# Broadcasting the sampled row maxima on chip: PE spread and ACT copy in place of the DRAM round trip, with a shorter lead time

A Trainium2 kernel in Tile, reviewed for correctness before it was run.

## The reference

~~~python
import numpy as np
import jax
import jax.numpy as jnp
def _softmax(x, axis=-1):
    return jax.nn.softmax(x, axis=axis)
def _gelu(x):
    return jax.nn.gelu(x, approximate=True)
def _silu(x):
    return jax.nn.silu(x)
def _sigmoid(x):
    return jax.nn.sigmoid(x)
def _layernorm(x, axis=-1, eps=1e-05):
    m = jnp.mean(x, axis=axis, keepdims=True)
    v = jnp.var(x, axis=axis, keepdims=True)
    return (x - m) / jnp.sqrt(v + eps)
def _scatter_add(tgt, idx, src, axis=0):
    return tgt.at[idx].add(src)
def _segment_sum(src, seg, n):
    return jax.ops.segment_sum(src, seg, n)
kernel_name = 'mk_xattn_seq_d1_seqx_r2_996935'
def setup_inputs(seed: int=0):
    np.random.seed(seed)
    _w = jnp.asarray
    def _rec_inputs():
        import jax
        import jax.numpy as jnp
        _rk = jax.random.key(seed)
        x = 7.22e-05 + 1 * jax.random.normal(jax.random.fold_in(_rk, 1), (1, 4096, 512), jnp.float32)
        _lenS = 4096 - jax.random.randint(jax.random.fold_in(_rk, 7), (1,), 0, max(1, 4096 // 4) + 1, jnp.int32)
        _lenS2 = 3202 - jax.random.randint(jax.random.fold_in(_rk, 8), (1,), 0, max(1, 3202 // 4) + 1, jnp.int32)
        _ctx_1024P = jax.random.normal(jax.random.fold_in(_rk, 11), (1, 16, 512), jnp.float32)
        _ctx_1024c = jax.random.dirichlet(jax.random.fold_in(_rk, 511), 0.3 * jnp.ones((16,), jnp.float32), (1, 3202))
        _ctx_1024t = jnp.einsum('bsk,bkd->bsd', _ctx_1024c, _ctx_1024P)
        _ctx_1024t = _ctx_1024t * jax.lax.rsqrt(jnp.mean(jnp.square(_ctx_1024t)) + 1e-12) * 0.953939
        ctx_1024 = 4.13588e-05 + 0.999923 * (_ctx_1024t + 0.3 * jax.random.normal(jax.random.fold_in(_rk, 611), (1, 3202, 512), jnp.float32))
        itok_BxS2_4_31999 = jax.random.randint(jax.random.fold_in(_rk, 12), (1, 3202), 4, 16000, jnp.int32)
        _ctxb_2048x64P = jax.random.normal(jax.random.fold_in(_rk, 13), (1, 16, 64), jnp.float32)
        _ctxb_2048x64c = jax.random.dirichlet(jax.random.fold_in(_rk, 513), 0.3 * jnp.ones((16,), jnp.float32), (1, 3202))
        _ctxb_2048x64t = jnp.einsum('bsk,bkd->bsd', _ctxb_2048x64c, _ctxb_2048x64P)
        _ctxb_2048x64t = _ctxb_2048x64t * jax.lax.rsqrt(jnp.mean(jnp.square(_ctxb_2048x64t)) + 1e-12) * 0.953939
        ctxb_2048x64 = 0.50053 + 0.288505 * (_ctxb_2048x64t + 0.3 * jax.random.normal(jax.random.fold_in(_rk, 613), (1, 3202, 64), jnp.float32))
        return (x, ctx_1024, itok_BxS2_4_31999, ctxb_2048x64)
    x, ctx_1024, itok_BxS2_4_31999, ctxb_2048x64 = _rec_inputs()
    def _L0_xattn_setup():
        import jax, jax.numpy as jnp
        import numpy as np
        BATCH, T, H, S, P, NH = (4, 1024, 512, 64, 64, 8)
        HD = H // NH
        def _layernorm(x, g, b):
            mu = jnp.mean(x, axis=-1, keepdims=True)
            var = jnp.mean((x - mu) ** 2, axis=-1, keepdims=True)
            return (x - mu) * jax.lax.rsqrt(var + 1e-05) * g + b
        def _mha(q_in, kv_in, W_qkv, b_qkv, W_o, b_o):
            Wq, Wk, Wv = jnp.split(W_qkv, 3, axis=0)
            bq, bk, bv = jnp.split(b_qkv, 3, axis=0)
            def heads(x, W, b):
                y = x @ W.T + b
                return y.reshape(y.shape[0], y.shape[1], NH, HD).transpose(0, 2, 1, 3)
            q, k, v = (heads(q_in, Wq, bq), heads(kv_in, Wk, bk), heads(kv_in, Wv, bv))
            scores = jnp.einsum('bhqd,bhkd->bhqk', q, k) * (1.0 / np.sqrt(HD))
            attn = jax.nn.softmax(scores, axis=-1)
            out = jnp.einsum('bhqk,bhkd->bhqd', attn, v)
            out = out.transpose(0, 2, 1, 3).reshape(q_in.shape)
            return out @ W_o.T + b_o
        key = jax.random.key(seed)
        ks = jax.random.split(key, 16)
        sH = 1.0 / np.sqrt(H)
        d = {}
        d['builder_state'] = jax.random.normal(ks[0], (BATCH, T, H), jnp.float32)
        d['base_state'] = jax.random.normal(ks[1], (BATCH, T, H), jnp.float32)
        d['input_ids'] = jax.random.randint(ks[2], (BATCH, T), 0, 16000)
        d['program_probs'] = jax.random.uniform(ks[3], (BATCH, T, P), jnp.float32)
        d['A'] = jax.random.normal(ks[4], (S, S), jnp.float32) * (0.5 / np.sqrt(S))
        d['Bmat'] = jax.random.normal(ks[5], (H, S), jnp.float32) * sH
        d['Cmat'] = jax.random.normal(ks[6], (S, H), jnp.float32) * (1.0 / np.sqrt(S))
        d['W_in'] = jax.random.normal(ks[7], (H, H), jnp.float32) * sH
        d['b_in'] = jnp.zeros((H,), jnp.float32)
        d['W_qkv'] = jax.random.normal(ks[8], (3 * H, H), jnp.float32) * sH
        d['b_qkv'] = jnp.zeros((3 * H,), jnp.float32)
        d['W_o'] = jax.random.normal(ks[9], (H, H), jnp.float32) * sH
        d['b_o'] = jnp.zeros((H,), jnp.float32)
        d['W_prog'] = jax.random.normal(ks[10], (H, P), jnp.float32) * (1.0 / np.sqrt(P))
        d['b_prog'] = jnp.zeros((H,), jnp.float32)
        d['g1'] = jnp.ones((H,), jnp.float32)
        d['beta1'] = jnp.zeros((H,), jnp.float32)
        d['g2'] = jnp.ones((H,), jnp.float32)
        d['beta2'] = jnp.zeros((H,), jnp.float32)
        return d
    _L0_xattn_all = _L0_xattn_setup()
    _L0_xattn_in = {k: v for k, v in _L0_xattn_all.items() if k in ('A', 'Bmat', 'Cmat', 'W_in', 'b_in', 'W_qkv', 'b_qkv', 'W_o', 'b_o', 'W_prog', 'b_prog', 'g1', 'beta1', 'g2', 'beta2')}
    del _L0_xattn_all
    return {'x': x, 'ctx_1024': ctx_1024, 'itok_BxS2_4_31999': itok_BxS2_4_31999, 'ctxb_2048x64': ctxb_2048x64, 'L0_xattn_A': _L0_xattn_in['A'], 'L0_xattn_Bmat': _L0_xattn_in['Bmat'], 'L0_xattn_Cmat': _L0_xattn_in['Cmat'], 'L0_xattn_W_in': _L0_xattn_in['W_in'], 'L0_xattn_b_in': _L0_xattn_in['b_in'], 'L0_xattn_W_qkv': _L0_xattn_in['W_qkv'], 'L0_xattn_b_qkv': _L0_xattn_in['b_qkv'], 'L0_xattn_W_o': _L0_xattn_in['W_o'], 'L0_xattn_b_o': _L0_xattn_in['b_o'], 'L0_xattn_W_prog': _L0_xattn_in['W_prog'], 'L0_xattn_b_prog': _L0_xattn_in['b_prog'], 'L0_xattn_g1': _L0_xattn_in['g1'], 'L0_xattn_beta1': _L0_xattn_in['beta1'], 'L0_xattn_g2': _L0_xattn_in['g2'], 'L0_xattn_beta2': _L0_xattn_in['beta2']}
def reference(x, ctx_1024, itok_BxS2_4_31999, ctxb_2048x64, L0_xattn_A, L0_xattn_Bmat, L0_xattn_Cmat, L0_xattn_W_in, L0_xattn_b_in, L0_xattn_W_qkv, L0_xattn_b_qkv, L0_xattn_W_o, L0_xattn_b_o, L0_xattn_W_prog, L0_xattn_b_prog, L0_xattn_g1, L0_xattn_beta1, L0_xattn_g2, L0_xattn_beta2):
    import jax
    import jax.numpy as jnp
    def _L0_xattn_ref(builder_state, base_state, input_ids, program_probs, A, Bmat, Cmat, W_in, b_in, W_qkv, b_qkv, W_o, b_o, W_prog, b_prog, g1, beta1, g2, beta2):
        import jax, jax.numpy as jnp
        import numpy as np
        BATCH, T, H, S, P, NH = (4, 1024, 512, 64, 64, 8)
        HD = H // NH
        def _layernorm(x, g, b):
            mu = jnp.mean(x, axis=-1, keepdims=True)
            var = jnp.mean((x - mu) ** 2, axis=-1, keepdims=True)
            return (x - mu) * jax.lax.rsqrt(var + 1e-05) * g + b
        def _mha(q_in, kv_in, W_qkv, b_qkv, W_o, b_o):
            Wq, Wk, Wv = jnp.split(W_qkv, 3, axis=0)
            bq, bk, bv = jnp.split(b_qkv, 3, axis=0)
            def heads(x, W, b):
                y = x @ W.T + b
                return y.reshape(y.shape[0], y.shape[1], NH, HD).transpose(0, 2, 1, 3)
            q, k, v = (heads(q_in, Wq, bq), heads(kv_in, Wk, bk), heads(kv_in, Wv, bv))
            scores = jnp.einsum('bhqd,bhkd->bhqk', q, k) * (1.0 / np.sqrt(HD))
            attn = jax.nn.softmax(scores, axis=-1)
            out = jnp.einsum('bhqk,bhkd->bhqd', attn, v)
            out = out.transpose(0, 2, 1, 3).reshape(q_in.shape)
            return out @ W_o.T + b_o
        residual = builder_state
        x = _layernorm(builder_state, g1, beta1)
        base_n = _layernorm(base_state, g1, beta1)
        x = residual + _mha(x, base_n, W_qkv, b_qkv, W_o, b_o)
        residual = x
        xn = _layernorm(x, g2, beta2)
        U = (xn @ W_in.T + b_in) @ Bmat
        def step(s, u_t):
            s = jax.nn.silu(s @ A.T) + u_t
            return (s, s)
        _, states = jax.lax.scan(step, jnp.zeros((builder_state.shape[0], S), U.dtype), U.transpose(1, 0, 2))
        ssm_out = jnp.einsum('tbs,sh->bth', states, Cmat)
        x = residual + ssm_out
        mod = program_probs.mean(axis=1) @ W_prog.T + b_prog
        return x + mod[:, None, :]
    x = _L0_xattn_ref(x, ctx_1024, itok_BxS2_4_31999, ctxb_2048x64, L0_xattn_A, L0_xattn_Bmat, L0_xattn_Cmat, L0_xattn_W_in, L0_xattn_b_in, L0_xattn_W_qkv, L0_xattn_b_qkv, L0_xattn_W_o, L0_xattn_b_o, L0_xattn_W_prog, L0_xattn_b_prog, L0_xattn_g1, L0_xattn_beta1, L0_xattn_g2, L0_xattn_beta2)
    return x
_drawn_inputs = setup_inputs
def setup_inputs(seed=0):
    import zlib
    import numpy as np
    out = dict(_drawn_inputs(seed))
    spreads = {'L0_xattn_b_in': (0.0, 0.1),
     'L0_xattn_b_qkv': (0.0, 0.1),
     'L0_xattn_b_o': (0.0, 0.1),
     'L0_xattn_b_prog': (0.0, 0.1),
     'L0_xattn_g1': (1.0, 0.2),
     'L0_xattn_beta1': (0.0, 0.1),
     'L0_xattn_g2': (1.0, 0.2),
     'L0_xattn_beta2': (0.0, 0.1)}
    factors = {}
    for name, (base, spread) in spreads.items():
        noise = np.random.default_rng([zlib.crc32(name.encode()), seed]).standard_normal(out[name].shape)
        drawn = base * np.exp(spread * noise) if base else spread * noise
        out[name] = jnp.asarray(drawn.astype(out[name].dtype))
    for name, factor in factors.items():
        out[name] = (out[name] * factor).astype(out[name].dtype)
    return out
~~~

## The kernel before

This version passed the check below.

Parts that the change does not touch are left out, as marked.

~~~python
import heapq
from contextlib import ExitStack
from functools import partial
import concourse.bass as bass
import concourse.tile as tile
from concourse import mybir
from concourse.masks import make_identity
from concourse._compat import with_exitstack
F32 = mybir.dt.float32
BF16 = mybir.dt.bfloat16
I32 = mybir.dt.int32
AF = mybir.ActivationFunctionType
ALU = mybir.AluOpType
AX = mybir.AxisListType
PSUM = bass.MemoryType.PSUM
DRAM = bass.MemoryType.DRAM
T, S2, H, NH, HD, NS = 4096, 3202, 512, 8, 64, 64
P = 128
NC = H // P
NCH = 26
CK = 124
NDC = NCH // 2
GC = 4
QB = 512
NQB = T // QB
NT = QB // P
QU = QB // 2
LAG = 2
EPS = 1e-5
L = 16
LT = 8
PRE = 2 * LT
NCK = T // L // 2
NP = 20
TOL = 2.0**-21
RISE = 2.0**30
STEP = 2150
QSTEP, RSTEP = 12 * STEP, 12 * STEP
# ... lines 39 to 42 left out
class Plan:
    LATE = {"PE": 110, "DVE": 130, "ACT": 110, "POOL": 100, "SP": 3000}
    ENTER, LEAVE = 110, 147
    KEEP, ALONE = 0, 1000
    SHIFT = {}
# ... lines 48 to 63 left out
    def order(self):
# ... lines 65 to 83 left out
        while len(out) < len(pieces):
            for e in self.LATE:
# ... lines 86 to 88 left out
                for p in ready[e]:
                    if fits(p):
                        due = p["due"]
                        if e == "PE" and p["kind"] is None:
                            if last is None:
                                due -= self.KEEP
# ... lines 95 to 102 left out
                cost = p["cost"]
                if e == "PE":
                    if p["kind"] != last:
                        cost += self.LEAVE if p["kind"] else self.ENTER
# ... lines 107 to 141 left out
    b_qkv: bass.AP,
    wo_t: bass.AP,
    b_o: bass.AP,
    wprog_t: bass.AP,
    b_prog: bass.AP,
    g1: bass.AP,
    beta1: bass.AP,
    g2: bass.AP,
    beta2: bass.AP,
    out: bass.AP,
):
    nc = tc.nc
    dram = ctx.enter_context(tc.tile_pool(name="dram", bufs=1, space=DRAM))
    x1d = dram.tile([T, H], F32, name="x1d")
    kd = dram.tile([NC, NDC, P, 2 * CK], F32, name="kd")
    vd = dram.tile([NC, NDC, CK, 2, P], F32, name="vd")
    const = ctx.enter_context(tc.tile_pool(name="const", bufs=1))
    u = const.tile([P, L, NCK], F32, name="u")
    END = NCK - QU // L
    nc.gpsimd.memset(u[NS:, :, END:], 0.0)
    ident = const.tile([P, P], F32, name="ident")
    make_identity(nc, ident)
    ones = const.tile([P, HD], F32, name="ones")
    nc.vector.memset(ones, 1.0)
    neg_half = const.tile([P, 1], F32, name="neg_half")
    nc.gpsimd.memset(neg_half, -0.5)
    g1s = const.tile([P, NC], F32, name="g1s")
    be1s = const.tile([P, NC], F32, name="be1s")
    g2s = const.tile([P, NC], F32, name="g2s")
    be2s = const.tile([P, NC], F32, name="be2s")
    bqkv = const.tile([P, 3 * NC], F32, name="bqkv")
    wc = const.tile([P, NC, NS], F32, name="wc")
    bu = const.tile([P, 1], F32, name="bu")
    bu2 = const.tile([P, 1], F32, name="bu2")
    rowb = const.tile([P, H], F32, name="rowb")
    modb = const.tile([P, H], F32, name="modb")
    rises = const.tile([P, 4 * NC * NQB], F32, name="rises")
    a_t = const.tile([P, P], F32, name="a_t")
    nc.vector.memset(a_t, 0.0)
    actx = ctx.enter_context(ExitStack())
    kv = actx.enter_context(tc.tile_pool(name="kv", bufs=1))
    wq = kv.tile([P, NC, H], F32, name="wq")
    wo = kv.tile([P, NC, H], F32, name="wo")
    ln = actx.enter_context(tc.tile_pool(name="ln", bufs=2))
    def stats(xt, n, name, pool=None):
        pool = pool or ln
        st = pool.tile([P, nc.vector.BN_STATS_DIM], F32, tag="st", name=f"st_{name}")
        nc.vector.bn_stats(st[:n], xt[:n])
        mv = pool.tile([P, nc.vector.BN_AGGR_DIM], F32, tag="mv", name=f"mv_{name}")
        nc.vector.bn_aggr(mv[:n], st[:n])
        return mv
    def factors(mv, n, name, pool=None):
        pool = pool or ln
        ve = pool.tile([P, 1], F32, tag="ve", name=f"ve_{name}")
        nc.gpsimd.tensor_scalar(ve[:n], mv[:n, 1:2], EPS, None, ALU.add)
        rstd = pool.tile([P, 1], F32, tag="rstd", name=f"rstd_{name}")
        nc.gpsimd.tensor_tensor(rstd[:n], ve[:n], neg_half[:n], ALU.pow)
        nmr = pool.tile([P, 1], F32, tag="nmr", name=f"nmr_{name}")
        nc.gpsimd.tensor_scalar(
            nmr[:n], mv[:n, 0:1], rstd[:n], -1.0, ALU.mult, ALU.mult
        )
        return rstd, nmr
    def scaled(xt, fs, n, name, pool=None):
        rstd, nmr = fs
        xh = (pool or ln).tile([P, H], F32, tag="xh", name=f"xh_{name}")
# ... lines 207 to 214 left out
    def transposes(pool, tag, xh, n, name):
        name = f"tp_{name}"
        tp = pool.tile([P, NC, P], F32, tag=tag, name=name) if pool else m_tile([P, NC, P], name)
        for c in range(NC):
            nc.tensor.transpose(
                tp[:, c, :n], xh[:n, c * P : (c + 1) * P], ident[:n, :n]
            )
        return tp[:, :, :n]
    xp_ = actx.enter_context(tc.tile_pool(name="xp", bufs=2))
    xnp = actx.enter_context(tc.tile_pool(name="xnp", bufs=2))
    qp = actx.enter_context(tc.tile_pool(name="qp", bufs=6))
    ps_m = actx.enter_context(tc.tile_pool(name="ps_m", bufs=1, space=PSUM))
    m_pools = [ps_m]
    def m_tile(shape, name):
        pool = m_pools.pop(0)
        m_pools.append(pool)
        return pool.tile(shape, F32, tag="m", name=name)
    qt = {}
    def turned(xn, xh, t, name):
        tp = transposes(None, "m", xh, P, name)
        yield
        nc.scalar.copy(xn[:, :, t * P : (t + 1) * P], tp)
    def heads(Q, hp, xns):
        pq = m_tile([P, 512], f"pq_{Q}_{hp}")
        for half in range(2):
            if half:
                yield
            for i in range(NC):
                nc.tensor.matmul(
                    pq[:, half * QU : (half + 1) * QU],
                    wq[:, i, hp * P : (hp + 1) * P],
                    xns[half][:, i, :],
# ... lines 247 to 250 left out
        t = qp.tile([P, QB], F32, tag="q", name=f"q_{Q}_{hp}")
# ... lines 252 to 256 left out
    def first_queries(x0):
        xns = []
        for half in range(2):
            xn = xnp.tile([P, NC, QU], F32, tag="xn", name=f"xn_0_{half}")
# ... lines 261 to 279 left out
    kps = prep.enter_context(tc.tile_pool(name="kps", bufs=2, space=PSUM))
    m_pools.append(prep.enter_context(tc.tile_pool(name="ps_p", bufs=1, space=PSUM)))
    wp = prep.enter_context(tc.tile_pool(name="wkv", bufs=1))
    cin = prep.enter_context(tc.tile_pool(name="cin", bufs=3))
    ctp = prep.enter_context(tc.tile_pool(name="cT", bufs=2))
    wsrc = wqkv_t.rearrange("(c p) o -> p c o", p=P)
    bias = const.tile([P, 3 * NC], F32, name="bias")
    wk = wp.tile([P, NC, H], F32, name="wk")
    wv = wp.tile([P, NC, H], F32, name="wv")
    raw = [wp.tile([P, NC, H], F32, name=f"raw_{k}") for k in "qkv"]
    def fetch_w(k, queue, part=slice(0, NC)):
        queue.dma_start(raw[k][:, part], wsrc[:, part, k * H : (k + 1) * H])
    def gain(k, w):
# ... lines 293 to 296 left out
    def shift(k):
# ... lines 298 to 304 left out
        row = wp.tile([1, H], F32, name=f"shift_{k}")
# ... lines 306 to 321 left out
    def side():
        fetch_w(0, nc.scalar)
        yield from shift(2)
        win = wp.tile([P, NC, H], F32, name="win")
        nc.scalar.dma_start(win, w_in.rearrange("(c p) i -> p c i", p=P))
        bm = wp.tile([P, NC, NS], F32, name="bm")
        nc.scalar.dma_start(bm, bmat.rearrange("(c p) s -> p c s", p=P))
        bi = wp.tile([P, NC], F32, name="bi")
# ... lines 330 to 332 left out
        cb = wp.tile([P, S2 // P, NS], F32, name="cb")
        a = S2 // P * P
        nc.scalar.dma_start(cb, ctxb[:a, :].rearrange("(p c) d -> p c d", p=P))
        cb2 = wp.tile([S2 - a, NS], F32, name="cb2")
        nc.scalar.dma_start(cb2, ctxb[a:, :])
        x0 = wp.tile([P, NT, H], F32, name="x0")
# ... lines 339 to 342 left out
        wp_t = wp.tile([NS, H], F32, name="wp_t")
# ... lines 344 to 354 left out
        wct = wp.tile([NS, H], F32, name="wct")
# ... lines 356 to 363 left out
        wcr = wp.tile([P, NC, NS], F32, name="wcr")
# ... lines 365 to 383 left out
        sums = wp.tile([P, NS], F32, name="sums")
# ... lines 385 to 395 left out
        mean = wp.tile([NS, 1], F32, name="mean")
# ... lines 397 to 413 left out
    def load_chunk(c):
        if c < NCH:
            n = keys(c)
            xt = cin.tile([CK, H], F32, tag="cx", name=f"cx_{c}", bufs=8)
# ... lines 418 to 422 left out
    def turn_chunk(c):
        if c < NCH:
            g, n = c // GC, keys(c)
            if c % GC == 0:
                cts[g] = ctp.tile([P, NC, GC * CK], F32, tag="ct", name=f"ct_{g}")
# ... lines 428 to 430 left out
    with tc.manual_schedule():
# ... lines 432 to 451 left out
        for c in range(NCH):
# ... lines 453 to 456 left out
            pv = kps.tile([P, 512], F32, tag="v", name=f"pv_{c}")
# ... lines 458 to 466 left out
            vs = cin.tile([CK, NC, P], F32, tag="vs", name=f"vs_{c}")
# ... lines 468 to 481 left out
            for hp in range(NC):
                pk = kps.tile([P, 512], F32, tag="k", name=f"pk_{g}_{hp}")
# ... lines 484 to 491 left out
                ks = cin.tile([P, GC * CK], F32, tag="ks", name=f"ks_{g}_{hp}")
# ... lines 493 to 495 left out
                for b in range(g * GC, c + 1, 2):
                    m, k = 2 * keys(b), key0(b) - key0(g * GC)
                    nc.sync.dma_start(kd[hp, b // 2, :, :m], ks[:, k : k + m])
                for _ in range(2 if g > 1 else 1):
                    next(work, None)
# ... lines 501 to 504 left out
    ps_s = lctx.enter_context(tc.tile_pool(name="ps_s", bufs=2, space=PSUM))
    ps_n = lctx.enter_context(tc.tile_pool(name="ps_n", bufs=1, space=PSUM))
    m_pools[:] = [ps_m, ps_n]
    ps_o = lctx.enter_context(tc.tile_pool(name="ps_o", bufs=1, space=PSUM))
    accp = actx.enter_context(tc.tile_pool(name="accp", bufs=2))
    op = actx.enter_context(tc.tile_pool(name="op", bufs=6))
    small = actx.enter_context(tc.tile_pool(name="small", bufs=2))
    kp = lctx.enter_context(tc.tile_pool(name="kp", bufs=NDC))
    sp_ = lctx.enter_context(tc.tile_pool(name="sp_", bufs=NP))
    o_t = {}
    def scores(w, c):
        n, q = keys(2 * c), w["q"]
        s = ps_s.tile([P, 2, 2, QU], F32, tag="s", name=f"s_{w['name']}_{c}")
        for b in range(2):
            for k0, k1 in ((0, HD), (HD, n)):
                for a in range(2):
                    r = slice(a * HD, (a + 1) * HD)
                    nc.tensor.matmul(
                        s[k0:k1, a, b, :],
                        kts[(*w["at"][:2], c)][r, b * n + k0 : b * n + k1],
                        q[r],
                        start=True,
                        stop=True,
                        skip_group_check=True,
                    )
        w["ps"][c] = s
    def sample(w):
        Q, hp, half = w["at"]
        k, n = kts[Q, hp, 0], keys(0)
        s = ps_s.tile([P, 2, 2, QU], F32, tag="s", name=f"sm_{w['name']}")
        s = w["sample"] = s.rearrange("p a b q -> p a (b q)")
        for t in range(2):
            for h in range(2):
                for a in range(2):
                    r = slice(a * HD, (a + 1) * HD)
                    q = half * QU + t * P + h * HD
                    nc.tensor.matmul(
                        s[h * HD : (h + 1) * HD, a, t * n : (t + 1) * n],
                        qt[Q, hp][r, q : q + HD],
                        k[r, :n],
                        start=True,
                        stop=True,
                        skip_group_check=True,
                    )
    def maximum(w):
        n = keys(0)
        w["m"] = small.tile([P, 2, 2], F32, tag="m", name=f"m_{w['name']}")
        nc.vector.tensor_reduce(
            w["m"],
            w["sample"][:, :, : 2 * n].rearrange("p a (t n) -> p a t n", n=n),
            AX.X,
            ALU.max,
        )
    def put(w):
        w["row"] = dram.tile([2, 2, P], F32, name=f"row_{w['name']}")
        nc.sync.dma_start(w["row"].rearrange("a t p -> p a t"), w["m"])
    def base(w):
        w["base"] = accp.tile([CK, 2, QU], F32, tag="base", name=f"base_{w['name']}")
        nc.sync.dma_start(
            w["base"].rearrange("k a q -> k (a q)"),
            w["row"].rearrange("(o a) t p -> o (a t p)", o=1).to_broadcast([CK, 2 * QU]),
        )
    def subtract(w, c):
        n = keys(2 * c)
        t = sp_.tile([CK, 2, 2, QU], F32, tag="s", name=f"p_{w['name']}_{c}")
        w["s"][c] = t
        nc.vector.tensor_tensor(
            t[:n],
            w["ps"][c][:n],
            w["base"][:n].unsqueeze(2).to_broadcast([n, 2, 2, QU]),
            ALU.subtract,
        )
    def weights(w, c):
        n, t = keys(2 * c), w["s"][c]
        nc.scalar.activation(t[:n], t[:n], AF.Exp)
    def add(w, c, engine):
        n, t = keys(2 * c), w["s"][c]
        before = w["s"][0] if c == 1 else w["acc"]
        if c == 1:
            w["acc"] = accp.tile([CK, 2, 2, QU], F32, tag="acc", name=f"acc_{w['name']}")
        engine.tensor_tensor(w["acc"][:n], t[:n], before[:n], ALU.add)
    def fold(w):
        acc = w["acc"]
        nc.gpsimd.tensor_tensor(acc[:, :, 0, :], acc[:, :, 0, :], acc[:, :, 1, :], ALU.add)
    def product(w, c):
        n, t = keys(2 * c), w["s"][c]
        if c == 0:
            w["po"] = ps_o.tile([P, 2, 2 * QU], F32, tag="o", name=f"po_{w['name']}")
        for b in range(2):
            for a in range(2):
                for k, (k0, k1) in enumerate(((0, HD), (HD, n))):
                    nc.tensor.matmul(
                        w["po"][a * HD : (a + 1) * HD, k, :QU],
                        vts[(*w["at"][:2], c)][k0:k1, b, a * HD : (a + 1) * HD],
                        t[k0:k1, a, b, :],
                        start=(c == 0 and b == 0),
                        stop=(c == NDC - 1 and b == 1),
                        skip_group_check=True,
                    )
    def sums(w):
        w["pd"] = [m_tile([P, 512], f"pd_{w['name']}_{k}") for k in range(2)]
        for a in range(2):
            for k, (k0, k1) in enumerate(((0, HD), (HD, CK))):
                nc.tensor.matmul(
                    w["pd"][k][a * HD : (a + 1) * HD, :QU],
                    ones[k0:k1],
                    w["acc"][k0:k1, a, 0, :],
                    start=True,
                    stop=True,
                )
    def output(w):
        Q, hp, half = w["at"]
        o = o_t[Q, hp, half] = op.tile([P, QU], F32, tag="o", name=f"o_{w['name']}", bufs=12)
        nc.scalar.copy(o, w["po"][:, 0, :QU])
    def join(w):
        o = o_t[w["at"]]
        nc.vector.tensor_tensor(o, w["po"][:, 1, :QU], o, ALU.add)
    def finish(w, i, d, plan):
        name = w["name"]
        last = w["last"]
        def denominators(k):
            if k == 0:
                w["rd"] = op.tile([P, QU], F32, tag="rd", name=f"rd_{name}", bufs=2)
            to = w["rd"] if k == 0 else op.tile([P, QU], F32, tag="junk", name=f"junk_{name}", bufs=1)
            nc.scalar.activation(
                to, w["pd"][k][:, :QU], AF.Copy, accum_out=rises[:, 2 * i + k : 2 * i + k + 1]
            )
        def whole():
            nc.vector.tensor_tensor(w["rd"], w["pd"][1][:, :QU], w["rd"], ALU.add)
        def inverse(part):
            nc.vector.reciprocal(w["rd"][:, part], w["rd"][:, part])
        def scale(part):
            o = o_t[w["at"]][:, part]
            nc.vector.tensor_tensor(o, o, w["rd"][:, part], ALU.mult)
        plan.add(("output", i), "ACT", 360, partial(output, w), [("product", i, NDC - 1)], d, ["o_"])
        plan.add(("join", i), "DVE", 430, partial(join, w), [("output", i)], d + 500, [],
                 [("o", ("product", i, 0))])
        plan.add(("fold", i), "POOL", 1250, partial(fold, w), [("add", i, NDC - 1)], d + 500)
        plan.add(("sums", i), "PE", 450, partial(sums, w), [("fold", i)], d + 1000,
                 ["m", "m"], [("acc", ("add", i, 1))], "quarters")
        for k in range(2):
            plan.add(("den", i, k), "ACT", 420, partial(denominators, k), [("den", i, 0) if k else ("sums", i)], d + 2500 + k,
# ... lines 647 to 657 left out
    def norm_pieces(plan, k, get, d, after, name, give):
        v = {}
        def mean_():
            xh = v["xh"] = ln.tile([P, H], F32, tag="xh", name=f"xh_{name}")
            v["nm"] = ln.tile([P, 1], F32, tag="nm", name=f"nm_{name}")
# ... lines 663 to 665 left out
        def spread_():
            v["sq"] = ln.tile([P, 1], F32, tag="sq", name=f"sq_{name}")
# ... lines 668 to 670 left out
        def factors_():
            rstd = v["rstd"] = ln.tile([P, 1], F32, tag="rstd", name=f"rstd_{name}")
# ... lines 673 to 686 left out
    def queries(plan, Q, d):
        xns, copied = [], []
        for t in range(NT):
# ... lines 690 to 692 left out
            def load(v=v, r=r):
                v["x"] = xp_.tile([P, H], F32, tag="x", name=f"x_{r}", bufs=3)
# ... lines 695 to 698 left out
            def turn(t=t, nv=nv, r=r, v=v):
                if t % 2 == 0:
                    xns.append(
                        xnp.tile([P, NC, QU], F32, tag="xn", name=f"xn_{Q}_{t // 2}")
# ... lines 703 to 725 left out
    def project(plan, Q, tiles, d, index):
        for t in tiles:
# ... lines 728 to 730 left out
            def load(v=v, r=r):
                v["x"] = xp_.tile([P, H], F32, tag="x", name=f"xr_{r}", bufs=3)
                nc.sync.dma_start(v["x"], x[r : r + P, :])
            def row(v=v):
                nc.gpsimd.tensor_tensor(v["x"], v["x"], rowb, ALU.add)
            def outs(part, v=v, r=r, t=t):
# ... lines 737 to 746 left out
            def x1_(v=v, r=r):
                v["x1"] = xp_.tile([P, H], F32, tag="x1", name=f"x1_{r}")
# ... lines 749 to 751 left out
            def store(v=v, r=r):
                nc.sync.dma_start(x1d[r : r + P, :], v["x"])
            units_ = [index[Q, c, t // 2] for c in range(NC)]
            plan.add((*k, "load"), "SP", 60, load, [from_(d - 4 * STEP)], d - 4 * STEP, ["x"])
            plan.add((*k, "row"), "POOL", 1240, row, [(*k, "load")], d - STEP)
            o_ = [("o_", ("output", i)) for i in units_]
            plan.add((*k, "outs"), "PE", 1850, partial(outs, 0),
                     [("scale", i, 0) for i in units_] + [(*k, "row")], d, ["m", "x1"], o_)
            plan.add((*k, "outs2"), "PE", 1850, partial(outs, 1), [(*k, "outs")], d + 1, [], o_)
            plan.add((*k, "x1"), "DVE", 620, x1_, [(*k, "outs2")], d + STEP, [],
                     [("m", (*k, "outs"))])
            nv = norm_pieces(plan, k, lambda v=v: v["x1"], d + STEP, [(*k, "x1")], f"y{r}",
                             ("x1", (*k, "outs")))
            plan.add((*k, "mod"), "POOL", 1240, mod, [(*k, "x1")], d + 2 * STEP, [],
                     [("x1", (*k, "outs"))])
            plan.add((*k, "store"), "SP", 60, store, [(*k, "mod")], d + 3 * STEP, [],
                     [("x", (*k, "load"))])
            def turn(v=v, nv=nv, r=r):
                v["tp"] = transposes(None, "m", nv["xh"], P, f"y{r}")
            def copy(v=v, r=r):
                v["xn"] = xp_.tile([P, NC, P], F32, tag="xn2", name=f"xn2_{r}", bufs=1)
                nc.scalar.copy(v["xn"], v["tp"])
            half, c0 = divmod(r // L, NCK)
            hs = slice(half * NS, (half + 1) * NS)
            def inputs(v=v, r=r, hs=hs):
                v["pu"] = m_tile([P, P], f"pu_{r}")
                for c in range(NC):
                    nc.tensor.matmul(
# ... lines 780 to 782 left out
            def kept(v=v, hs=hs, c0=c0):
# ... lines 784 to 789 left out
                )
            plan.add((*k, "turn"), "PE", 600, turn, [(*k, "scaled")], d + 5 * STEP, ["m", "xn2"],
                     [("xh", (*k, "mean"))])
            plan.add((*k, "copy"), "ACT", 475, copy, [(*k, "turn")], d + 6 * STEP, [],
                     [("m", (*k, "turn"))])
            plan.add((*k, "inputs"), "PE", 1050, inputs, [(*k, "copy")], d + 7 * STEP, ["m"],
                     [("xn2", (*k, "turn"))])
            plan.add((*k, "kept"), "ACT", 260, kept, [(*k, "inputs")], d + 8 * STEP, [],
                     [("m", (*k, "inputs"))])
            d += RSTEP
    kts, vts = {}, {}
    def load_k(i, c):
        Q, hp, half = units[i]
        if half == 0 or Q == NQB - 1:
            t = kp.tile([P, 2 * CK], F32, tag="k", name=f"k_{Q}_{hp}_{half}_{c}")
            n = 2 * keys(2 * c)
            nc.sync.dma_start(t[:, :n], kd[hp, c, :, :n])
            kts[Q, hp, c] = t
    def load_v(i, c):
        Q, hp, half = units[i]
        if half == 0 or Q == NQB - 1:
            t = kp.tile([CK, 2, P], F32, tag="v", name=f"v_{Q}_{hp}_{half}_{c}")
            n = keys(2 * c)
            nc.sync.dma_start(t[:n], vd[hp, c, :n])
            vts[Q, hp, c] = t
    units = [(Q, hp, half) for Q in range(NQB - 1) for hp in range(NC) for half in range(2)]
    units += [(NQB - 1, hp, half) for half in range(2) for hp in range(NC)]
    steps = [(i, c) for i in range(len(units)) for c in range(NDC)]
    AHEAD, REF = 8, 7
    DVE_SUMS = (3, 7, 11)
    LAST_SUMS = (2, 4, 6, 8, 10, 12)
    A_PACE, B_PACE = 1500, 1900
    ws = {}
    x1r = x1d.rearrange("(v c j) o -> v j c o", v=2, j=L)
    outr = out.rearrange("(v c j) o -> v j c o", v=2, j=L)
    counts = (NCK, END)
    sv, rows, xl = {}, {}, []
    LAST = T - QU
    def fetch(j):
        if j not in rows:
            rows[j] = sp_.tile([P, 2, H], F32, tag="s", name=f"row_{j}")
        for v, n in enumerate(counts):
            nc.sync.dma_start(rows[j][:n, v, :], x1r[v, j, :n])
    def last_fetch():
        for g in range(2):
            r = LAST + g * P
            t = xp_.tile([P, H], F32, tag="x", name=f"xr_{r}", bufs=3)
            nc.sync.dma_start(t, x[r : r + P, :])
            xl.append(t)
        t = qp.tile([P, QB], F32, tag="q", name="c2")
        for k in (0, NS):
            nc.sync.dma_start(t[k : k + NS], cmat)
        sv["c2"] = t
        one = sp_.tile([P, 8, NCK], F32, tag="s", name="scan_1")
# ... lines 844 to 847 left out
        two = sp_.tile([P, 1024], F32, tag="s", name="scan_2")
# ... lines 849 to 857 left out
    def terms(q, start):
        z = sv["z"][:, q % 2]
        if q:
            nc.tensor.matmul(z, a_t, u[:, 4 * q - 1 : 4 * q + 3, :], start=True, stop=True)
            return
        if start is not None:
            nc.tensor.matmul(z[:, 0, :], a_t, start, start=True, stop=True)
        nc.tensor.matmul(
            z[:, 1:, :], a_t, u[:, :3, :], start=start is None, stop=True,
            skip_group_check=True,
        )
    def sweep(k, start, end, d=0, pace=0, after=()):
        def terms_(q):
            terms(q, None if start is None else sv[start][:, :NCK])
        def z_(j):
            nc.tensor.matmul(
                sv["z"][:, j // 4 % 2, j % 4, :], a_t, sv["h"][(j - 1) % 3],
                start=False, stop=True, skip_group_check=True,
            )
        def tanh_(j):
            nc.scalar.activation(sv["th"][j % 2], sv["z"][:, j // 4 % 2, j % 4, :], AF.Tanh, scale=0.5)
        def h_(j):
# ... lines 880 to 883 left out
            nc.vector.scalar_tensor_tensor(
                h, sv["th"][j % 2], 1.0, sv["z"][:, j // 4 % 2, j % 4, :], ALU.add, ALU.mult
            )
        def last_():
# ... lines 888 to 890 left out
        for j in range(L):
            q = j // 4
            if j % 4 == 0:
                free = [(k, "h", 4 * q - 5)] if q > 1 else list(after)
                yield (k, "terms", q), "PE", 950, partial(terms_, q), free, d - 3 * pace if q else d
            if j or start is not None:
                if j:
# ... lines 898 to 908 left out
    def states(j, h):
        s = sv["s"][j % 2]
        nc.gpsimd.tensor_tensor(s, h, u[:, j, :], ALU.add)
        return s
    def products(j, s, part=slice(0, H)):
        for v, n in enumerate(counts):
            r = slice(v * NS, (v + 1) * NS)
# ... lines 916 to 919 left out
    def outputs(j):
        n = counts[1]
        spread = j % 3 < 2
        def row(v):
            return rows[j][: counts[v], v, :]
        def copied():
# ... lines 926 to 957 left out
    def ready_scan():
        sv["z"] = ps_s.tile([P, 2, 4, NCK], F32, tag="s", name="z")
        yb = ps_s.tile([P, 2, H], F32, tag="s", name="py")
# ... lines 961 to 972 left out
    def last_rows(plan, d):
        n = len(units) - 1
        v = dict(x1={}, xh={}, tp={}, pu={}, fs={})
        def wide():
            t = sp_.tile([P, 2, H], F32, tag="s", name="xn_l")
            v["xn"] = [t[:, g, :].rearrange("p (c k) -> p c k", c=NC) for g in range(2)]
            sv["y"] = sp_.tile([P, 2, H], F32, tag="s", name="y_l")
        def x1_(g):
            if g == 0:
                wide()
            v["x1"][g] = xp_.tile([P, H], F32, tag="x1", name=f"x1_l{g}")
# ... lines 984 to 1023 left out
        def on_(t):
            nc.tensor.matmul(z_(t), a_t, hs_(t - 1), start=False, stop=True, skip_group_check=True)
        def tanh_(t):
            nc.scalar.activation(sv["thl"], z_(t), AF.Tanh, scale=0.5)
        def h_(t):
            nc.vector.scalar_tensor_tensor(hs_(t), sv["thl"], 1.0, z_(t), ALU.add, ALU.mult)
        def from_():
            nc.vector.tensor_tensor(
# ... lines 1032 to 1035 left out
        for g in range(2):
            plan.add(("last", NC - 1, g), "PE", 950, partial(last_products, NC - 1, [g]),
                     [("scale", n, g), ("last", NC - 2)], d + g)
            plan.add(("l.x1", g), "DVE", 690, partial(x1_, g), [("last", NC - 1, g), "rows"] + ([("l.x1", 0)] if g else []), d + g,
                     ["x1"] + ([] if g else ["p", "p"]))
            plan.add(("l.stats", g), "DVE", 870, partial(stats_, g), [("l.x1", g)], d + g)
            plan.add(("l.factors", g), "POOL", 1100, partial(factors_, g), [("l.stats", g)], d + g)
            plan.add(("l.scaled", g), "ACT", 800, partial(scaled_, g), [("l.factors", g)], d + g)
            plan.add(("l.turn", g), "PE", 570, partial(turn_, g), [("l.scaled", g), "close"], d + g, ["mt"])
            plan.add(("l.copy", g), "ACT", 590, partial(copy_, g), [("l.turn", g)], d + g, [],
                     [("mt", ("l.turn", g))])
            plan.add(("l.inputs", g), "PE", 1050, partial(inputs_, g), [("l.copy", g)], d + g, ["mt"])
            plan.add(("l.kept", g), "DVE", 350 if g else 500, partial(kept_, g), [("l.inputs", g)],
                     d + g, [], [("mt", ("l.inputs", g))])
            plan.add(("l.mod", g), "POOL", 1250, partial(mod_, g), [("l.x1", g), ("l.factors", 1)],
                     d + 6 * STEP)
            plan.add(("l.store", g), "SP", 350, partial(store_, g), [("l.mod", g)], d + 6 * STEP)
        plan.add("l.terms", "PE", 900, terms_, [("l.kept", g) for g in range(2)], d, ["mt"])
        for t in range(PRE + LT):
            if t:
                plan.add(("l.z", t), "PE", 300, partial(on_, t), [("l.h", t - 1)], d)
            plan.add(("l.tanh", t), "ACT", 180, partial(tanh_, t), [("l.z", t) if t else "l.terms"], d)
            plan.add(("l.h", t), "DVE", 180, partial(h_, t), [("l.tanh", t)], d)
        plan.add("l.from", "DVE", 180, from_, [("l.h", PRE)], d + 7 * STEP)
        plan.add("l.states", "DVE", 290, states_, [("l.h", PRE + LT - 1)], d, [], [("mt", "l.terms")])
    def last_ys(name):
        sl = sv["sl"]
        for g in range(2):
            hs = slice(g * NS, (g + 1) * NS)
            py = sv["pyl"] if g else m_tile([P, H], f"py_{name}")
            sv["pyl", g] = py
            nc.tensor.matmul(py, sl[hs, 1:], sv["c2"][hs], start=True, stop=True)
    def last_output(g):
        nc.vector.scalar_tensor_tensor(
            xl[g], sv["pyl", g], 0.5, xl[g], ALU.mult, ALU.add
        )
        queue = nc.scalar if g else nc.sync
        queue.dma_start(out[LAST + g * P : LAST + (g + 1) * P, :], xl[g])
    def neighbours():
        sl = sv["sl"]
        nc.vector.tensor_copy(sl[:NS, 0:1], sv["end0"][NS:, END : END + 1])
        nc.vector.tensor_copy(sl[NS:, 0:1], sl[:NS, P:])
    def unit(plan, i):
        Q, hp, half = units[i]
        w = ws[i] = dict(name=f"{Q}_{hp}_{half}", at=units[i], s={}, ps={}, last=i == len(units) - 1)
        s0 = i * NDC
        def scores_(c):
            g = s0 + c
            if g + AHEAD < len(steps):
                load_k(*steps[g + AHEAD])
                load_v(*steps[g + AHEAD])
            w["q"] = qt[Q, hp][:, half * QU : (half + 1) * QU]
            scores(w, c)
        def product_(c):
            product(w, c)
        q = [("q", Q, hp)] if Q or hp else []
        d = max(s0 - REF, 0) * STEP
        free = [("less", i - 2, NDC - 1)] if i > 1 else []
        plan.add(("sample", i), "PE", 430, partial(sample, w), q + free, d, ["s"],
                 [("q", ("heads", Q, hp))], "quarters")
        plan.add(("maximum", i), "DVE", 670, partial(maximum, w), [("sample", i)], d + 1000,
                 ["max"], [("s", ("sample", i))])
        plan.add(("put", i), "SP", 100, partial(put, w), [("maximum", i)], d + 2000, [],
                 [("max", ("maximum", i))])
        plan.add(("base", i), "SP", 100, partial(base, w), [("put", i)], d + 5000, ["base"])
        fast = LAST_SUMS if w["last"] else DVE_SUMS
        for c in range(NDC):
            d = (s0 + c) * STEP
            g = s0 + c - NDC + AHEAD
            old = [("product", *divmod(g, NDC))] if g >= 0 else []
            plan.add(("scores", i, c), "PE", 860, partial(scores_, c), q + old, d, ["s"],
                     [("q", ("heads", Q, hp))], "quarters")
            plan.add(("less", i, c), "DVE", 1219, partial(subtract, w, c),
                     [("scores", i, c), ("base", i)], d + 1000, ["p"],
                     [("s", ("scores", i, c)), ("base", ("base", i))])
            plan.add(("weights", i, c), "ACT", 1061, partial(weights, w, c), [("less", i, c)],
                     d + 2200)
            d += LAG * STEP
            p = ("p", ("less", i, c))
            plan.add(("product", i, c), "PE", 860, partial(product_, c),
                     [("weights", i, c)] + ([("product", i, c - 1)] if c else []),
                     d + 1000, [] if c else ["o"], [p], "quarters")
            if c:
                dve = c in fast
                plan.add(("add", i, c), "DVE" if dve else "POOL", 1400 if dve else 2382,
                         partial(add, w, c, nc.vector if dve else nc.gpsimd),
                         [("weights", i, c), ("weights" if c == 1 else "add", i, c - 1)], d + 1200,
                         ["acc"] if c == 1 else [],
                         [p] + ([("p", ("less", i, 0))] if c == 1 else []))
# ... lines 1125 to 1127 left out
    def drain(plan):
        n = len(units) - 1
        d = len(steps) * STEP
        stored = [("row", NQB - 1, t, "store") for t in range(NT // 2)]
        plan.add("fetch", "SP", 500, last_fetch, stored + [("less", n, NDC - 1)], d,
                 ["x", "x", "q", "p", "p"])
        def rows_():
            for g in range(2):
                nc.gpsimd.tensor_tensor(xl[g], xl[g], rowb, ALU.add)
        plan.add("rows", "POOL", 2560, rows_, ["fetch"], d + 4 * STEP)
        kept_ = [("row", NQB - 1, t, "kept") for t in range(NT // 2)]
        plan.add("start", "DVE", 600, ready_scan, ["fetch"] + kept_, d + 2 * STEP, ["s", "s"])
        for c in range(NC - 1):
            i = units.index((NQB - 1, c, 1))
            plan.add(("last", c), "PE", 1900, partial(last_products, c),
                     ["start", ("scale", i, 0)] + ([("last", c - 1)] if c else []), d + (2 + 2 * c) * STEP)
        for j in range(L):
            plan.add(("fetch", j), "SP", 100, partial(fetch, j),
                     ["fetch", ("product", n, j // 2)], d + (5 + j / 2) * STEP, ["p"])
        for p in sweep("a", None, "end1", d + 3 * STEP, A_PACE, ["start"]):
# ... lines 1148 to 1152 left out
        def close():
            m_pools[:] = [ps_m]
        ended = [("row", Q, t, "kept") for Q, n_ in ((NQB - 2, NT), (NQB - 1, NT // 2)) for t in range(n_)]
        plan.add("close", "SP", 0, close, [("whole", n), *ended], d, ["m", "m"])
        def places():
            two = ps_o.tile([P, 2, H], F32, tag="o", name="py_o")
            sv["py"][0] = [ps_n.tile([P, H], F32, tag="m", name="py_n"), two[:, 0, :]]
            sv["pyl"] = two[:, 1, :]
        def products_(j, part):
            if j == 0 and part == 0:
                places()
            products(j, sv["s"][j % 2], slice(part * QU, (part + 1) * QU))
        free = [("join", n), "close"], [("l.x1", g) for g in range(2)]
        for j in range(L):
# ... lines 1167 to 1169 left out
            for part in range(2):
                plan.add(("products", j, part), "PE", 590, partial(products_, j, part),
                         [("states", j), *free[j % 2]], e + 1000 + part)
            free[j % 2].clear()
# ... lines 1174 to 1208 left out
    ud = dram.tile([NS, T], F32, name="ud")
# ... lines 1210 to 1318 left out
    with tc.manual_schedule():
# ... lines 1320 to 1349 left out
        nbad = small.tile([1, 1], I32, tag="nbad", name="nbad")
# ... lines 1351 to 1388 left out
_L = "L0_xattn_"
_INS = [
# ... lines 1391 to 1409 left out
def kernel(**inputs):
# ... lines 1411 to 1417 left out
    for name, lay in _INS:
# ... lines 1419 to 1421 left out
        args.append(
            nc.dram_tensor(
# ... lines 1424 to 1426 left out
    args.append(nc.dram_tensor("out_dram", (T, H), F32, kind="ExternalOutput").ap())
# ... lines 1428 to 1432 left out
~~~

## The change

Each attention unit subtracts a sampled per-query maximum from its scores, and that maximum must be replicated over all key partitions. The old code wrote the maxima to DRAM and read them back with a broadcast DMA. The new code multiplies a doubled identity by the maxima (`spots`), lets four 64-row matmuls against `ones` sum the diagonals into one PSUM tile (`spread`), and copies that to `base` on ScalarE. With the DMA latency gone, the chain starts five steps ahead instead of seven.

~~~diff
--- before.py
+++ after.py
@@ -162,8 +162,10 @@
     ident = const.tile([P, P], F32, name="ident")
     make_identity(nc, ident)
     ones = const.tile([P, HD], F32, name="ones")
     nc.vector.memset(ones, 1.0)
+    twice = const.tile([P, HD], F32, name="twice")
+    nc.vector.tensor_tensor(twice, ident[:, :HD], ident[:, HD:], ALU.add)
     neg_half = const.tile([P, 1], F32, name="neg_half")
     nc.gpsimd.memset(neg_half, -0.5)
     g1s = const.tile([P, NC], F32, name="g1s")
     be1s = const.tile([P, NC], F32, name="be1s")
@@ -554,16 +556,30 @@
             w["sample"][:, :, : 2 * n].rearrange("p a (t n) -> p a t n", n=n),
             AX.X,
             ALU.max,
         )
-    def put(w):
-        w["row"] = dram.tile([2, 2, P], F32, name=f"row_{w['name']}")
-        nc.sync.dma_start(w["row"].rearrange("a t p -> p a t"), w["m"])
+    def spots(w):
+        w["spots"] = small.tile([P, 4, HD], F32, tag="spots", name=f"spots_{w['name']}")
+        nc.vector.tensor_tensor(
+            w["spots"],
+            twice.unsqueeze(1).to_broadcast([P, 4, HD]),
+            w["m"].rearrange("p a t -> p (a t)").unsqueeze(2).to_broadcast([P, 4, HD]),
+            ALU.mult,
+        )
+    def spread(w):
+        mb = w["mb"] = m_tile([P, 4, 2, HD], f"mb_{w['name']}")
+        for k0, k1 in ((0, HD), (HD, CK)):
+            for h in range(2):
+                r = slice(h * HD, (h + 1) * HD)
+                nc.tensor.matmul(
+                    mb[k0:k1, :, h, :], ones[r, : k1 - k0], w["spots"][r],
+                    start=True, stop=True, skip_group_check=True,
+                )
     def base(w):
         w["base"] = accp.tile([CK, 2, QU], F32, tag="base", name=f"base_{w['name']}")
-        nc.sync.dma_start(
+        nc.scalar.copy(
             w["base"].rearrange("k a q -> k (a q)"),
-            w["row"].rearrange("(o a) t p -> o (a t p)", o=1).to_broadcast([CK, 2 * QU]),
+            w["mb"][:CK].rearrange("k t h q -> k (t h q)"),
         )
     def subtract(w, c):
         n = keys(2 * c)
         t = sp_.tile([CK, 2, 2, QU], F32, tag="s", name=f"p_{w['name']}_{c}")
@@ -814,9 +830,9 @@
             vts[Q, hp, c] = t
     units = [(Q, hp, half) for Q in range(NQB - 1) for hp in range(NC) for half in range(2)]
     units += [(NQB - 1, hp, half) for half in range(2) for hp in range(NC)]
     steps = [(i, c) for i in range(len(units)) for c in range(NDC)]
-    AHEAD, REF = 8, 7
+    AHEAD, REF = 8, 5
     DVE_SUMS = (3, 7, 11)
     LAST_SUMS = (2, 4, 6, 8, 10, 12)
     A_PACE, B_PACE = 1500, 1900
     ws = {}
@@ -1094,11 +1110,13 @@
         plan.add(("sample", i), "PE", 430, partial(sample, w), q + free, d, ["s"],
                  [("q", ("heads", Q, hp))], "quarters")
         plan.add(("maximum", i), "DVE", 670, partial(maximum, w), [("sample", i)], d + 1000,
                  ["max"], [("s", ("sample", i))])
-        plan.add(("put", i), "SP", 100, partial(put, w), [("maximum", i)], d + 2000, [],
-                 [("max", ("maximum", i))])
-        plan.add(("base", i), "SP", 100, partial(base, w), [("put", i)], d + 5000, ["base"])
+        plan.add(("spots", i), "DVE", 400, partial(spots, w), [("maximum", i)], d + 2000)
+        plan.add(("spread", i), "PE", 450, partial(spread, w), [("spots", i)], d + 3000, ["m"],
+                 [("max", ("maximum", i))], "quarters")
+        plan.add(("base", i), "ACT", 590, partial(base, w), [("spread", i)], d + 4500, ["base"],
+                 [("m", ("spread", i))])
         fast = LAST_SUMS if w["last"] else DVE_SUMS
         for c in range(NDC):
             d = (s0 + c) * STEP
             g = s0 + c - NDC + AHEAD
~~~

## The check

The check is the build for the chip, then a run in the instruction-level simulator with its race detector on. The run must end, and the outputs must be finite and agree with the reference within bounds. The ways it can end:

A. it passes
B. a data race: two accesses to the same memory (SBUF, PSUM or DRAM) that nothing orders, a PSUM bank conflict among them
C. a semaphore race: a wait that different increments can meet, or an increment or clear that is not ordered with a wait and can change what the wait sees
D. deadlock or hang: instructions wait on each other for ever, whether the build finds the cycle, the simulator stops, or the run times out
E. NaN or inf turns up in an output or on the way
F. wrong values: finite, but they differ from the reference by more than the check allows
G. a read of memory that was never written or still holds another tile's data, or an access out of bounds
H. the build refuses the kernel: no space, an operand or instruction that the hardware rules do not allow, or a check of the builder such as low-precision accumulation
I. the chip stops the program with an error

## The review, before the run

**Layout.** `twice[p, j]` is 1 where `p % 64 == j`, so `spots[p, (a t), j]` holds `m[p, a, t]` on that diagonal and 0 elsewhere. Summing the 64 rows of half `h` against ones gives `mb[k, (a t), h, j] = m[h*64+j, a, t]`. The flat position is `a*256 + t*128 + h*64 + j`, which is `a*QU + t*P + p`. That is the order `subtract` expects of `base`. Safe.

**Uninitialised reads.** `sample` fills all 128 partitions, so `m` and `spots` are complete. The key ranges (0,64) and (64,124) cover `mb[:CK]`, and `base` reads nothing above 124. Safe.

**Numerics.** Each output is one value plus 63 zeros. Both key halves do the same sums, so the shift is common to all keys and softmax cancels it. Finite maxima give no NaN from `0 * m`.

**Written bits.** Every matmul in `spread` has `start=True` and none accumulates. A later start clears bits but leaves the data of the other columns, as already happens with `b` in `scores`.

**Space.** `mb` is 4*2*64 fp32, exactly one 2 KiB bank. PSUM stays at 1+1+4+2 = 8 banks. SBUF grows by 256 B for `twice` and 2 KiB for two `spots` slots. The visible pools come to about 203 KiB of roughly 208.

**Slots.** `max` is now returned by `spread`, after both `m` and `spots` have been read, which matches `bufs=2` on both tags. `spread` takes one `m` and `base` returns it. The `base` slot is available because `sample` already waits for `("less", i - 2, NDC - 1)`. No wait cycle is visible. `m_tile` alternates between two one-slot pools, so one more short user changes the parity. Pieces of mixed lifetime already shared this rotation, and `sums` and `close` take both slots. A small deadlock risk remains in the hidden planner.

**Cross-engine order.** DVE to PE to ACT to DVE goes through tracked tiles, so each handoff gets its semaphore. The removed DRAM row leaves no reader behind.

**PE row tiles against PSUM banks.** This place deserves the least trust. In `spread` the inner loop is `for h in range(2)` with `r = slice(h * HD, (h + 1) * HD)`. `h=0` therefore uses PE rows 0-63 and `h=1` rows 64-127. Both write `mb[k0:k1, :, h, :]`: the same key partitions, hence the same quadrants, and the same single bank. Only the columns differ.

The Trainium skill's PSUM page says different row tiles cannot access one PSUM bank at the same time and that software must order them. It reports that such writes to one bank and quadrant raise a collision from four fp32 columns up. Here each matmul writes 256 columns.

Nothing orders the pair: they are adjacent on the PE queue, with no semaphore and no dependence between their columns. The tensor engine page says matmuls in different row groups start a few nanoseconds apart and overlap, so program order does not separate them. The planned cost of 450 equals that of `sums`, which also issues four 256-column matmuls. The plan thus counts on the overlap.

The rest of the kernel avoids this:
- `scores` and `sample` choose the row tile by `a`, and `a` also chooses the bank of `s`.
- `product` chooses it by `k` and writes `po[..., k, :QU]`, with each `k` padded to a full bank and rejoined later by `join`.
- `sums` takes two `m` tiles, one per `k`.
- The scan outputs use separate banks per half.

`spread` is the only visible place where two row tiles share a bank and quadrant. One `m` tile per `h`, or a full-height contraction, would be clean. Disjoint columns do not help, because the conflict is by bank and quadrant.

The doubt is whether the checker models conflicts between two matmuls on the PE. If it treats the PE queue as fully ordered, the values are right and the version passes.

Chances: A 30, B 54, C 1, D 6, E 1, F 2, G 1, H 4, I 1.

Forecast: B

## The result

The version failed with a data race.

~~~text
PsumBankConflict: PSUM bank conflict (core 0): PE WRITE(mb_0_0_0_1437) and the earlier PE WRITE(mb_0_0_0_1437) both use PSUM bank 5, partitions 0-31, and nothing orders them: the earlier instruction is PE instruction #420 and engine PE is only synchronized with PE instructions through #399. PSUM collision: two Tensor Engine matmuls from different row tiles (stationary operands at SBUF partitions 0 and 64, tiling mode 64x64) write the same PSUM bank quadrant (partitions 0-63 and 0-63) without ordering. The PE array runs different row tiles of one tiling mode concurrently; on trn2 this is NRT error 1004 (PSUM_COLLISION) at 4 or more fp32 columns per matmul and silently wrong sums at 1-2 columns. Order the two with a semaphore wait, or put them on different banks. (neuron-cc's scheduler fences such pairs, in a pass concourse does not run; Tile serializes the accesses to each PSUM bank.)
Prior Instruction I-1438 :  PE Matmult wait:S[DVE_49]>=112 out=[dt.float32@mb_0_0_0_1437_set:[[512, 64], [128, 4], [1, 64]]] in=[dt.float32@spots_0_0_0_1422_set:[[256, 64], [1, 256]], dt.float32@ones_70_set:[[64, 64], [1, 64]]] start_tensor_calc=True stop_tensor_calc=True tile_size=(64, 64) tile_position=(0, 0) 
Current Instruction I-1439 :  PE Matmult out=[dt.float32@mb_0_0_0_1437_set+64:[[512, 64], [128, 4], [1, 64]]] in=[dt.float32@spots_0_0_0_1422_set+16384:[[256, 64], [1, 256]], dt.float32@ones_70_set+4096:[[64, 64], [1, 64]]] start_tensor_calc=True stop_tensor_calc=True tile_size=(64, 64) tile_position=(64, 0) 
~~~

## The repair

A later version passed the same check. Against the failing version:

~~~diff
--- before.py
+++ after.py
@@ -560,31 +560,32 @@
     def spots(w):
         w["spots"] = small.tile([P, 4, HD], F32, tag="spots", name=f"spots_{w['name']}")
         nc.vector.tensor_tensor(
             w["spots"],
             twice.unsqueeze(1).to_broadcast([P, 4, HD]),
             w["m"].rearrange("p a t -> p (a t)").unsqueeze(2).to_broadcast([P, 4, HD]),
             ALU.mult,
         )
     def spread(w):
-        mb = w["mb"] = m_tile([P, 4, 2, HD], f"mb_{w['name']}")
+        w["mb"] = [m_tile([P, 4 * HD], f"mb_{w['name']}_{h}") for h in range(2)]
         for k0, k1 in ((0, HD), (HD, CK)):
             for h in range(2):
                 r = slice(h * HD, (h + 1) * HD)
                 nc.tensor.matmul(
-                    mb[k0:k1, :, h, :], ones[r, : k1 - k0], w["spots"][r],
+                    w["mb"][h][k0:k1], ones[r, : k1 - k0], w["spots"][r],
                     start=True, stop=True, skip_group_check=True,
                 )
-    def base(w):
-        w["base"] = accp.tile([CK, 2, QU], F32, tag="base", name=f"base_{w['name']}")
+    def base(w, h):
+        if h == 0:
+            w["base"] = accp.tile([CK, 2, QU], F32, tag="base", name=f"base_{w['name']}")
         nc.scalar.copy(
-            w["base"].rearrange("k a q -> k (a q)"),
-            w["mb"][:CK].rearrange("k t h q -> k (t h q)"),
+            w["base"].rearrange("k a (t h q) -> k (a t) h q", t=2, h=2)[:, :, h, :],
+            w["mb"][h][:CK].rearrange("k (t q) -> k t q", q=HD),
         )
     def subtract(w, c):
         n = keys(2 * c)
         t = sp_.tile([CK, 2, 2, QU], F32, tag="s", name=f"p_{w['name']}_{c}")
         w["s"][c] = t
         nc.vector.tensor_tensor(
             t[:n],
             w["ps"][c][:n],
             w["base"][:n].unsqueeze(2).to_broadcast([n, 2, 2, QU]),
@@ -1106,32 +1107,34 @@
             product(w, c)
         q = [("q", Q, hp)] if Q or hp else []
         d = max(s0 - REF, 0) * STEP
         free = [("less", i - 2, NDC - 1)] if i > 1 else []
         plan.add(("sample", i), "PE", 430, partial(sample, w), q + free, d, ["s"],
                  [("q", ("heads", Q, hp))], "quarters")
         plan.add(("maximum", i), "DVE", 670, partial(maximum, w), [("sample", i)], d + 1000,
                  ["max"], [("s", ("sample", i))])
         plan.add(("spots", i), "DVE", 400, partial(spots, w), [("maximum", i)], d + 2000)
-        plan.add(("spread", i), "PE", 450, partial(spread, w), [("spots", i)], d + 3000, ["m"],
+        plan.add(("spread", i), "PE", 450, partial(spread, w), [("spots", i)], d + 3000, ["m", "m"],
                  [("max", ("maximum", i))], "quarters")
-        plan.add(("base", i), "ACT", 590, partial(base, w), [("spread", i)], d + 4500, ["base"],
+        plan.add(("base", i, 0), "ACT", 380, partial(base, w, 0), [("spread", i)], d + 4500, ["base"],
+                 [("m", ("spread", i))])
+        plan.add(("base", i, 1), "ACT", 380, partial(base, w, 1), [("base", i, 0)], d + 4501, [],
                  [("m", ("spread", i))])
         fast = LAST_SUMS if w["last"] else DVE_SUMS
         for c in range(NDC):
             d = (s0 + c) * STEP
             g = s0 + c - NDC + AHEAD
             old = [("product", *divmod(g, NDC))] if g >= 0 else []
             plan.add(("scores", i, c), "PE", 860, partial(scores_, c), q + old, d, ["s"],
                      [("q", ("heads", Q, hp))], "quarters")
             plan.add(("less", i, c), "DVE", 1219, partial(subtract, w, c),
-                     [("scores", i, c), ("base", i)], d + 1000, ["p"],
-                     [("s", ("scores", i, c)), ("base", ("base", i))])
+                     [("scores", i, c), ("base", i, 1)], d + 1000, ["p"],
+                     [("s", ("scores", i, c)), ("base", ("base", i, 0))])
             plan.add(("weights", i, c), "ACT", 1061, partial(weights, w, c), [("less", i, c)],
                      d + 2200)
             d += LAG * STEP
             p = ("p", ("less", i, c))
             plan.add(("product", i, c), "PE", 860, partial(product_, c),
                      [("weights", i, c)] + ([("product", i, c - 1)] if c else []),
                      d + 1000, [] if c else ["o"], [p], "quarters")
             if c:
                 dve = c in fast
~~~

## Which parts matter

Each of these was run through the same check:

- only the part of the repair at lines 574 to 581 (from `mb[k0:k1, :, h, :], ones[r, : k1 - k0], w["spots"][r],`) of the failing version: was refused by the build ("IndexError: slice (Some(0), Some(64), None) for dimension 0 is out of range [0, 4] for [4, 2, 64] /   line 1448, in kernel: xattn_ssm_kernel(tc, *args) /   line 1363, in xattn_ssm_kernel: piece()")
- the repair without its part at lines 569 to 569 (from `mb = w["mb"] = m_tile([P, 4, 2, HD], f"mb_{w['name']}")`) of the failing version: was refused by the build ("IndexError: slice (Some(0), Some(64), None) for dimension 0 is out of range [0, 4] for [4, 2, 64] /   line 1450, in kernel: xattn_ssm_kernel(tc, *args) /   line 1365, in xattn_ssm_kernel: piece()")

## Why

**The fault.** `spread` issues its matmuls in this inner loop:

`for h in range(2):`
`r = slice(h * HD, (h + 1) * HD)`
`mb[k0:k1, :, h, :], ones[r, : k1 - k0], w["spots"][r],`

The contraction rows `r` decide which PE row tile a matmul uses. For `h=0` the operands start at partition 0 and for `h=1` at partition 64. The output partitions are `k0:k1` in both cases, and in the output `h` only picks other columns of the same tile. `mb` has shape `[P, 4, 2, HD]`, which is 4\*2\*64 = 512 fp32, exactly one bank. Two different row tiles therefore write the same quadrants of the same bank in neighbouring instructions.

**How the message follows.** Both instructions belong to `mb_0_0_0`, the unit with `Q`, `hp` and `half` all 0. Both write 64 partitions from partition 0, so they come from the trip `(0, HD)`; the other trip writes 60.

- I-1438 is `h=0`. Its operands have no offset and its position is `tile_position=(0, 0)`.
- I-1439 is `h=1`. Its output is at +64 columns, `spots` at +16384 (64 rows of 256), `ones` at +4096 (64 rows of 64), and `tile_position=(64, 0)`.

I-1438 waits on the DVE, which fits the handoff of `spots`. I-1439 carries no wait. The tool says the PE is synchronised with its own instructions only through #399, while the earlier write is #420. Program order on the PE queue does not count, because row tiles of one tiling mode run concurrently. Each matmul writes 4\*64 = 256 columns, far above the 4 that the message names for error 1004.

The trip `(HD, CK)` has the same form on the upper quadrants. The run stopped before reporting on it.

**What removes it.** The repair takes two tiles, `m_tile([P, 4 * HD], f"mb_{w['name']}_{h}") for h in range(2)`, and the matmul writes `w["mb"][h][k0:k1]`. In the unit loop `m_pools` holds `ps_m` and `ps_n`, so two calls in a row land in different pools and hence different banks. Within one `spread`, every write to one bank then comes from one row tile of the contraction, and the two key ranges fall in different quadrants. This is a cure: the message itself offers "put them on different banks".

The tile line and the matmul line belong together. The part at lines 574 to 581 alone, and the repair without line 569, were both refused by the build with the same `IndexError`. There `w["mb"][h]` indexes the partitions of the old single tile and leaves `[4, 2, 64]`, which `[k0:k1]` overruns. Those runs show that the matmul line needs the tile line; they say nothing about the race.

**What only follows from it.** `base` is split into two copies because its source is now two tiles. Its destination view `"k a (t h q) -> k (a t) h q"` interleaves them into the old order. `spread` now asks for `["m", "m"]`, each `base` piece returns one, and `less` waits for `("base", i, 1)`. These plan lines were not run separately.

**What has no part in it.** `twice`, `spots`, the later return of `max`, and `REF` going from 7 to 5 are unchanged by the repair. The lead time cannot matter, since the two matmuls are issued inside one call.

**Not settled.** The message says Tile serialises accesses to each bank, yet no wait stood between these two; nothing shown explains why. Nor is it shown what values the failing version would have produced.

## On a chip

It would do harm on a chip. The Trainium skill's page "PSUM — Partial Sum Buffer" reports that two TensorE writes from different row tiles of one tiling mode into one bank and quadrant raise a collision, error 1004, from 4 fp32 columns per matmul, and each matmul here writes 256. This version was not run on a chip.

## The review in hindsight

The review named the cause and chose the right letter. The deciding step was to ask for each matmul which index sets the PE rows and which sets the bank: "the same key partitions, hence the same quadrants, and the same single bank. Only the columns differ." It then refused queue order as protection and compared `spread` with `scores`, `product` and `sums`, where the index that picks the rows also picks the bank.

One suggested remedy is incomplete. "One `m` tile per `h`, or a full-height contraction, would be clean" holds in its first half, which is what the repair does. The second half does not work with `spots` and `ones` as written. `twice` folds partitions `p` and `p + 64` onto one column, so summing all 128 rows would add the maxima of two different queries. A full-height contraction would need a changed operand, for example `spots` with 128 columns per `(a, t)`.

## What to carry to other kernels

When matmuls contract over fewer than 128 partitions, list for each one the start partition of its operands and the bank and quadrants of its output. Two matmuls from different row tiles of one tiling mode must not write the same bank and quadrant, even at disjoint columns, unless a wait or an explicit drain holds the later one until the earlier one is complete; program order on the PE queue does not keep them apart. The simple layout is to let the index that picks the contraction rows also pick the PSUM bank. Check this whenever a change packs several partial-height products into one PSUM tile.
